# A change to a kernel

A Trainium2 kernel in raw Bass. Each change is traced through the code before it is run; then its result is given, and at the end why.

## The inputs

From the reference program:

~~~python
kernel_name = 'mk_gnn_ffn_d2_gnn_r16_5e4a3f'
~~~

The reference program's inputs, by name, type and shape:

~~~text
x: float32 [3125, 256]
src: int32 [53125]
dst: int32 [53125]
L0_gnn_Wl0: float32 [256, 512]
L0_gnn_bl0: float32 [512]
L0_gnn_Wr0: float32 [256, 512]
L0_gnn_gamma0: float32 [512]
L0_gnn_beta0: float32 [512]
L0_gnn_Wl1: float32 [512, 512]
L0_gnn_bl1: float32 [512]
L0_gnn_Wr1: float32 [512, 512]
L0_gnn_gamma1: float32 [512]
L0_gnn_beta1: float32 [512]
L0_gnn_Wl2: float32 [512, 256]
L0_gnn_bl2: float32 [256]
L0_gnn_Wr2: float32 [512, 256]
L0_gnn_gamma2: float32 [256]
L0_gnn_beta2: float32 [256]
L0_ffn_W_fx: float32 [256, 512]
L0_ffn_b_fx: float32 [512]
L0_ffn_W_x: float32 [256, 512]
L0_ffn_b_x: float32 [512]
L0_ffn_W_slice: float32 [64, 64]
L0_ffn_b_slice: float32 [64]
L0_ffn_W_q: float32 [64, 64]
L0_ffn_W_k: float32 [64, 64]
L0_ffn_W_v: float32 [64, 64]
L0_ffn_W_out: float32 [512, 256]
L0_ffn_b_out: float32 [256]
L0_ffn_temperature: float32 [1, 8, 1, 1]
L1_gnn_W1: float32 [256, 256]
L1_gnn_b1: float32 [256]
L1_gnn_W2: float32 [256, 256]
L1_gnn_b2: float32 [256]
L1_gnn_a: float32 [1]
L1_ffn_Wr: float32 [256, 8]
L1_ffn_br: float32 [8]
L1_ffn_ln_g: float32 [8, 256]
L1_ffn_ln_b: float32 [8, 256]
L1_ffn_W1: float32 [8, 256, 1024]
L1_ffn_b1: float32 [8, 1024]
L1_ffn_W2: float32 [8, 1024, 256]
L1_ffn_b2: float32 [8, 256]
~~~

## The kernel

This version passes the check below. Parts that the changes do not touch are left out, as marked.

~~~python
import concourse.bass as bass
from concourse import mybir
from contextlib import ExitStack, contextmanager
P = 128
N = 3125
EDGES = 53125
F = 256
HID = 512
T = -(-N // P)
TAIL = N - (T - 1) * P
BT = 5
NB = T // BT
BC = BT * P
HB = BC // 2
# ... lines 15 to 33 left out
ALU, ACT, AX = mybir.AluOpType, mybir.ActivationFunctionType, mybir.AxisListType
class Order:
    def __init__(self, eng, sem):
        self.eng, self.sem, self.base, self.n, self.turn, self.per = eng, sem, 0, 0, None, 0
    def mark(self, ins):
        ins.then_inc(self.sem, 1)
        self.n += 1
    def settle(self):
        if self.turn is None:
            self.eng.wait_ge(self.sem, self.base + self.n)
        else:
            self.eng.wait_ge(self.sem, self.turn * self.per + (self.base + self.n))
    @contextmanager
    def loop(self, count, per):
        self.base, self.n = self.base + self.n, 0
        with self.eng.Fori(0, count) as i:
            self.turn, self.per = i, per
            yield i
            assert self.n == per, (self.n, per)
        self.base, self.n, self.turn = self.base + count * per, 0, None
# ... lines 54 to 60 left out
        self.base, self.n, self.turn = self.base + end * per, 0, None
def build(nc, x, src, dst, w, out):
    ctx = ExitStack()
    with ctx:
# ... lines 65 to 70 left out
        def runs(ap, **k):
            return ap.rearrange("p (a b) -> p a b", **k)
# ... lines 73 to 85 left out
        wr = sb("wr", [P, 2048])
        feat = sb("feat", [P, 4, BC])
        late = sb("late", [P, T * P])
        wxs = sb("wxs", [P, 2, HID])
        ident = sb("ident", [P, P])
        ident16 = sb("ident16", [P, P], fp16)
        ones = sb("ones", [P, P])
        ones16 = sb("ones16", [P, P], fp16)
# ... lines 94 to 103 left out
        amax = sb("amax", [P, T])
        sc = sb("sc", [P, 4])
        sc1 = sb("sc1", [1, 4])
        slice_bias = sb("slice_bias", [1, HID])
        chunk = [ring[:, :].bitcast(fp16)[:, q * BT * BC:(q + 1) * BT * BC].rearrange("p (s c) -> p s c", s=BT)
                 for q in range(NB)]
        chunk_flat = [ring[:, :].bitcast(fp16)[:, q * BT * BC:(q + 1) * BT * BC] for q in range(NB)]
        h16 = harena[:, :].bitcast(fp16)
# ... lines 112 to 116 left out
        ps = ctx.enter_context(nc.psum_tensor("ps", [P, 8, 512], fp32))
        ps16 = ps[:, :, :].bitcast(fp16)
# ... lines 119 to 146 left out
        urow = feat[:, 2:4, :].rearrange("p a b -> p (a b)").rearrange("p (t c) -> p t c", c=F)
        stage_rows = runs(harena[:, 6432:6432 + T * F], a=T)
# ... lines 149 to 162 left out
        weight_sum = late[:, 2600:2600 + HID]
        zero_row = harena[0:1, 9728:9728 + HID]
        wout = wl[0:DH, :].rearrange("p (h o) -> p h o", h=HEADS)
        wfx = wr[:, 0:1024].rearrange("p (d c) -> p d c", d=2)
        wconv = [wr[:, 1024 + k * 512:1536 + k * 512].rearrange("p (d c) -> p d c", d=2) for k in range(2)]
        bconv = [late[:, k * F:(k + 1) * F] for k in range(2)]
        slope = late[:, 512:513]
# ... lines 170 to 177 stand in the diff
        evec = late[:, 768:768 + 96]
        xn = runs(tarena[:, T * F:2 * T * F], a=T)
        got = [runs(tarena[:, k * T * F:(k + 1) * T * F], a=T) for k in range(2)]
        w1e = [ring[:, s * 4096:s * 4096 + 2048].rearrange("p (d h) -> p d h", d=2) for s in range(2)]
        w2e = [ring[:, s * 4096 + 2048:(s + 1) * 4096].rearrange("p (k o) -> p k o", k=EK) for s in range(2)]
        hT = [harena[:, s * 2048:(s + 1) * 2048].rearrange("p (k n) -> p k n", k=EK) for s in range(2)]
        xin = [runs(harena[:, 4096 + s * CT * F:4096 + (s + 1) * CT * F], a=CT) for s in range(2)]
        xeT = [runs(harena[:, 5120 + s * 2 * CAP:5120 + (s + 1) * 2 * CAP], a=2) for s in range(2)]
        yrow = [runs(harena[:, 6144 + s * CT * F:6144 + (s + 1) * CT * F], a=CT) for s in range(2)]
# ... lines 187 to 207 left out
        chunk_used = [sem(f"chunk_used{q}") for q in range(NB)]
        wr_in, wl_in, wr1_in, wl1_in, w2_in = map(sem, ("wr_in", "wl_in", "wr1_in", "wl1_in", "w2_in"))
        dve_order, pool_order = sem("dve_order"), sem("pool_order")
        ln_var, ln_std, bn_done = map(sem, ("ln_var", "ln_std", "bn_done"))
        sc_col, sc_row, sc_pow, sc_all, sc_ready = map(sem, ("scale_columns", "scale_across", "scale_power", "scale_spread", "scale_ready"))
        ad_ps, ad_sb = sem("ad_transposed"), sem("ad_copied")
        ad_out = [sem(f"ad_stored{s}") for s in range(2)]
        def fresh(tag, *names):
            return [sem(f"{tag}_{n}") for n in names]
        ent = [fresh(f"in{l}", "rows", "hi", "lo", "tps", "tcopied", "rps", "rdone") for l in range(3)] + [fresh("in3", "rows", "lo", "tps")]
        agg = [fresh(f"agg{l}", "mean", "ops", "odone") for l in range(3)]
        deg, degdone = fresh("agg0", "deg", "degdone")
        ffn_w, conv_w, moe_w = sem("ffn_weights_in"), sem("conv_weights_in"), sem("moe_weights_in")
# ... lines 221 to 228 stand in the diff
        e_in = [sem(f"chunk_rows_in{s}") for s in range(2)]
        w1_in = [sem(f"expert_W1_in{s}") for s in range(2)]
        w2e_in = [sem(f"expert_W2_in{s}") for s in range(2)]
        y_out = [sem(f"chunk_stored{s}") for s in range(2)]
        e_tps, e_xe, e_hps, e_gelu, e_yps, e_y = fresh("expert", "transposed", "inputs", "hidden", "gelus", "outputs", "rows_out")
        gathered = [sem(f"gathered{b}") for b in range(NB)]
        m_x, out_stored = fresh("moe", "x", "out_stored")
        block = ctx.enter_context(nc.Block())
        def nodes(b):
            return bass.ds(b * BC, BC)
        def two(ap):
            return ap.rearrange("p (h c) -> p h c", h=2)
        def three_stages(blocks, first, second, third, third_early=False):
            def turn(t, i):
                first(t, i)
                if third_early and (not isinstance(t, int) or t >= 2):
                    third(t - 2, (i - 2) % BT)
                if not isinstance(t, int) or t >= 1:
                    second(t - 1, (i - 1) % BT)
                if not third_early and (not isinstance(t, int) or t >= 2):
                    third(t - 2, (i - 2) % BT)
            for t in range(BT):
                turn(t, t)
            with blocks as b:
                for i in range(BT):
                    turn(b * BT + i, i)
            if third_early:
                third(T - 2, BT - 2)
            second(T - 1, BT - 1)
# ... lines 258 to 263 stand in the diff
        PASSES = [1, 2, 1]
        FIRST = [0, NB, 3 * NB, 4 * NB]
        @block.sync
        def _(sp):
            sp.wait_ge(filled, 2)
            cut = (P - 1) * EC
            for a, e in ((0, src), (1, dst)):
# ... lines 271 to 285 left out
            for c0 in range(0, SLOTS // P * F, AROW // 2):
                c1 = min(c0 + AROW // 2, SLOTS // P * F)
                sp.dma_start(tok_zero[:, c0:c1], zeros16.bitcast(fp32)[:, 0:c1 - c0]).then_inc(tok_zeroed, 16)
            with sp.Fori(0, NG // LOOK - 1) as i:
                for s in range(LOOK):
                    sp.wait_ge(compared, LOOK * i + (s + 1))
                    sp.dma_start(krow[:, s, :], key_rows[bass.ds(i * (LOOK * GE) + (s + LOOK) * GE, GE)].partition_broadcast(P)).then_inc(krow_in[s], 16)
            sp.wait_ge(scattered, NG * GQ * 16)
            def load_chunks(table, b, done):
                for q in range(NB):
                    sp.wait_ge(chunk_used[q], done)
                    sp.dma_start(chunk_flat[q], table[:, bass.ds(b, 1), q * BT * BC:(q + 1) * BT * BC].rearrange("p o e -> p (o e)")).then_inc(chunk_in[q], 16)
# ... lines 298 to 306 left out
            for q in range(NB):
                sp.wait_ge(chunk_used[q], FIRST[3] + 4 * NB + 1)
            sp.wait_ge(r_act, 2)
            for k0, k1, c0 in ((0, EK, 0), (EK, EK + 2, 64), (EK + 2, EV, 80)):
                sp.dma_start(evec_rows[:, :, k0:k1].rearrange("e p k -> p e k"),
                             evec[:, c0:c0 + EXPERTS * (k1 - k0)].rearrange("p (e k) -> p e k", e=EXPERTS), allow_slow_non_contiguous=True).then_inc(e_vec_out, 16)
# ... lines 313 to 351 left out
        def _(pool):
# ... lines 353 to 374 left out
            nc.gpsimd.tensor_copy(ident16[:, :], ident[:, :]).then_inc(consts_ready, 1)
# ... lines 376 to 392 left out
            pool.wait_ge(chunk_used[NB - 1], FIRST[3] + 1)
# ... lines 394 to 400 left out
            for k in range(2):
                pool.dma_start(wconv[k], w[f"L1_gnn_W{k + 1}"].rearrange("(d p) f -> p d f", p=P)).then_inc(conv_w, 16)
                pool.dma_start(bconv[k], w[f"L1_gnn_b{k + 1}"].partition_broadcast(P)).then_inc(conv_w, 16)
            pool.dma_start(slope, w["L1_gnn_a"].partition_broadcast(P)).then_inc(conv_w, 16)
# ... lines 405 to 410 left out
            with pool.Fori(0, NB) as b:
                for i in range(BT):
                    pool.wait_ge(f_sw, b * BT + (i + 1))
                    pool.wait_ge(f_sum, b * BT + (i + 1))
                    pool.nop(nofuse=True)
                    nc.gpsimd.tensor_tensor(weight_sum, weight_sum, sweight[:, i % 3, :], ALU.add).then_inc(f_sum, 1)
            pool.wait_ge(ffn_w, 16 * 7)
            nc.gpsimd.tensor_tensor(xrows[:, :, :], xrows[:, :, :], bout.unsqueeze(1).to_broadcast([P, T, F]), ALU.add).then_inc(f_bias, 1)
            rows, tps = conv[0:2]
            pool.wait_ge(c_h, NB)
            with pool.Fori(0, NB) as b:
                for i in range(BT):
                    pool.wait_ge(tps, b * BT + (T + i + 1))
                    pool.nop(nofuse=True)
                    nc.gpsimd.tensor_copy(urow[:, i:i + 1, :], rows2[:, bass.ds(b * BT + i, 1), :]).then_inc(rows, 1)
            pool.wait_ge(c_x, 1)
            o.mark(nc.gpsimd.iota(trash_i, pattern=[[0, 1]], base=SLOTS, channel_multiplier=1))
            nc.gpsimd.iota(chunk_no_i, pattern=[[1, CHUNKS]], base=0, channel_multiplier=0).then_inc(r_trash, 1)
            pool.wait_ge(e_xn, T)
            pool.wait_ge(r_dve, 5)
            pool.wait_ge(tok_zeroed, 16 * 3)
            for t in range(T):
                for k in range(2):
                    nc.gpsimd.indirect_dma_start(out=tok_in, out_offset=bass.IndirectOffsetOnAxis(ap=slot_in[:, k, t:t + 1], axis=0),
                                                 in_=xn[:, t, :], in_offset=None).then_inc(tok_sorted, 16)
# ... lines 436 to 442 left out
        def _(act):
            def wait(s, value):
                act.wait_ge(s, value)
                if not isinstance(value, int):
                    act.nop(nofuse=True)
            act.sem_inc(ad_out[0], 16)
            act.sem_inc(ad_out[1], 16)
            act.sem_inc(ad_sb, 1)
            for l in range(3):
                act.sem_inc(ent[l][1], 1)
                act.sem_inc(ent[l][4], 1)
                act.sem_inc(ent[l][6], 1)
# ... lines 455 to 464 left out
            def ln_sqrt(k):
                wait(ln_var, k)
                nc.scalar.activation(ln_s[:, :], ln_r[:, :], ACT.Sqrt).then_inc(ln_std, 1)
            def bn_sqrt(k, n):
                wait(ln_var, k)
                nc.scalar.activation(bn_k[:, 1, 0:n], bn_k[:, 0, 0:n], ACT.Sqrt).then_inc(ln_std, 1)
            def products_done(l, b, fo, nfo):
                _, _, _, _, _, rps, rdone = ent[l]
                wait(rps, b * nfo + (fo + 2))
# ... lines 474 to 477 left out
            wait(vec_in, 16 * 9)
            wait(zeroed, 16 * (NB + 1))
            wait(tok_zeroed, 16 * 3)
            wait(fold_dve, 5)
            rows, hi, lo, tps, tcopied, rps, rdone = ent[0]
            hh, _ = halves(F)
            with act.Fori(0, NB) as b:
                for i in range(BT):
                    wait(rows, b * BT + (i + 1))
                    nc.scalar.activation(hh[:, bass.ds(b * BT + i, 1), :], urow[:, i:i + 1, :], ACT.Copy, scale=LN_SCALE).then_inc(hi, 1)
                wait(tps, b + 2)
                wait(rps, b * 4 + 1)
                nc.scalar.activation(feat[:, 0:2, :], ps[:, 0:4, :].rearrange("p (f k) c -> p f (k c)", f=2)[:, :, 0:BC], ACT.Copy).then_inc(tcopied, 1)
                for fo in range(4):
                    products_done(0, b, fo, 4)
            with act.Fori(0, NB) as b:
                for q in range(NB):
                    store, s = astore[q % 2], q % 2
                    wait(ad_out[s], b * (16 * (3 - s)) + 16 * (q // 2 + 1))
                    for i in range(BT):
                        n = q * BT + i
                        wait(ad_ps, b * (NB * BT) + (n + 1))
                        nc.scalar.activation(store[:, i, :], ps16[:, 6 + n % 2, 0:BC], ACT.Copy).then_inc(ad_sb, 1)
                    wait(ad_sb, b * (NB * BT) + ((q + 1) * BT + 1))
                    act.dma_start(ad[:, q, bass.ds(b * (BT * BC), BT * BC)], store.rearrange("p i c -> p (i c)")).then_inc(ad_out[s], 16)
            bn_sqrt(2, 4)
            for l in (1, 2):
                rows, hi, lo, tps, tcopied, rps, rdone = ent[l]
                nfo = DIMS[l][1]
                hh, _ = halves(HID)
                wait(bn_done, l)
                if l == 1:
                    wait(sc_ready, 1)
                with act.Fori(0, NB) as b:
                    wait(tps, b * BT + 1)
                    wait(rps, b * nfo + 1)
                    for f in range(4):
                        nc.scalar.activation(feat[:, f, :], tfeat[:, f, nodes(b)], ACT.Relu,
                                             bias=bn_k[:, 3, f:f + 1], scale=bn_k[:, 0, f:f + 1]).then_inc(rows, 1)
                    for i in range(BT):
                        wait(tps, b * BT + (i + 2))
                        t = bass.ds(b * BT + i, 1)
                        if l == 1:
                            nc.scalar.activation(hh[:, t, :], ps[:, i % 4:i % 4 + 1, :], ACT.Copy, scale=sc[:, 0:1]).then_inc(hi, 1)
                        else:
                            nc.scalar.activation(stage_rows[:, t, :], ps[:, i % 4:i % 4 + 1, 0:F], ACT.Copy).then_inc(hi, 1)
                    for fo in range(nfo):
                        products_done(l, b, fo, nfo)
                if l == 2:
                    hh, _ = halves(F)
                    wait(sc_ready, 2)
                    with act.Fori(0, T) as t:
                        nc.scalar.activation(hh[:, bass.ds(t, 1), :], stage_rows[:, bass.ds(t, 1), :], ACT.Copy, scale=sc[:, 0:1]).then_inc(tcopied, 1)
                bn_sqrt(2 + l, nfo)
            rows, lo, tps = ent[3]
            wait(bn_done, 3)
            with act.Fori(0, NB) as b:
                wait(tps, b * BT + 1)
                for f in range(2):
                    nc.scalar.activation(feat[:, f, :], tfeat[:, f, nodes(b)], ACT.Relu,
# ... lines 538 to 544 stand in the diff
                wait(tps, b * BT + (base + BT + i + 1))
                nc.scalar.activation(columns, ps[:, bank, 0:F].rearrange("p (f c) -> p f c", f=2), ACT.Copy).then_inc(tcp, 1)
            def f_copy(t, i):
                wait(f_tps, t + 1)
                nc.scalar.activation(feat[:, 0:2, i * P:(i + 1) * P], ps[:, 7, 0:F].rearrange("p (f c) -> p f c", f=2), ACT.Copy).then_inc(f_tcp, 1)
            def f_exps(t, i):
                wait(f_sub, t + 2)
                nc.scalar.activation(logit[:, i % 3, :], logit[:, i % 3, :], ACT.Exp).then_inc(f_exp, 1)
            def f_weights(t, i):
                wait(f_used, t + (BT + 1))
                nc.scalar.activation(tfeat[:, :, bass.ds(t * P, P)], ps[:, 2 + i % 2, :].rearrange("p (k c) -> p k c", k=4), ACT.Copy).then_inc(f_swc, 1)
            three_stages(act.Fori(1, NB), f_copy, f_exps, f_weights)
            wait(f_dve, 6)
            nc.scalar.activation(att, att, ACT.Exp, scale=DH ** -0.5).then_inc(f_act, 1)
            wait(f_swc, T + 2)
            with act.Fori(0, NB) as b:
                for i in range(BT):
# ... lines 562 to 586 stand in the diff
                    transposed_copy(b, i, r_tps, r_tcp, i % 2, feat[:, 0:2, i * P:(i + 1) * P])
            ln_sqrt(8)
            wait(r_dve, 1)
            nc.scalar.activation(gate2, gate2, ACT.Exp).then_inc(r_act, 1)
            wait(r_pe, 1)
            nc.scalar.activation(evec, ps[:, 6, 0:96], ACT.Copy).then_inc(r_act, 1)
            with act.Fori(0, CHUNKS // 2) as g:
                for s in range(2):
                    for k in range(EK):
                        wait(e_hps, g * (2 * EK) + (s * EK + k + 1))
                        nc.scalar.activation(hT[s][:, k, :], ps[:, k % 4, 0:CAP], ACT.Gelu, bias=evc[s][:, k:k + 1]).then_inc(e_gelu, 1)
        @block.vector
        def _(dve):
# ... lines 600 to 602 left out
            for s in (ent[0][2], ent[1][2], ent[2][2], ent[3][1], degdone):
                dve.sem_inc(s, 1)
            for l in range(3):
                dve.sem_inc(agg[l][0], 1)
                dve.sem_inc(agg[l][2], 1)
            def step(ins):
                o.mark(ins)
                o.settle()
# ... lines 611 to 630 left out
            V.reciprocal(rtemp[0:1, :], temp_row).then_inc(fold_dve, 1)
# ... lines 632 to 661 left out
            def normalized(dst_ap, t, rows=xrows):
                return V.tensor_scalar(dst_ap, rows[:, bass.ds(t, 1), :].rearrange("p o c -> p (o c)"), ln_mv[:, bass.ds(t, 1), 0], ln_r[:, bass.ds(t, 1)],
                                       ALU.subtract, ALU.mult)
            def half_scale(k, cols):
                V.tensor_reduce(sc[:, 2:3], amax[:, 0:cols], AX.X, ALU.max).then_inc(sc_col, 1)
                dve.wait_ge(sc_row, k)
                step(V.tensor_reduce(sc1[:, 0:1], ps[0:1, 7, 0:P], AX.X, ALU.max))
                step(V.tensor_scalar(sc1[:, 1:2], sc1[:, 0:1], 1e-30, None, ALU.max))
                V.tensor_scalar(sc1[:, 2:3].bitcast(i32), sc1[:, 1:2].bitcast(i32), 0x7F800000, None, ALU.bitwise_and).then_inc(sc_pow, 1)
                dve.wait_ge(sc_all, k)
                step(V.tensor_scalar(sc[:, 1:2], ps[:, 7, P:P + 1], 2.0 ** -13, None, ALU.mult))
                V.reciprocal(sc[:, 0:1], sc[:, 1:2]).then_inc(sc_ready, 1)
# ... lines 674 to 693 left out
            rows, hi, lo, tps, tcopied, rps, rdone = ent[0]
            hh, hl = halves(F)
# ... lines 696 to 709 left out
            for l in range(3):
# ... lines 711 to 757 left out
                V.tensor_tensor(bn_k[:, 3, 0:nfo], vec[l][:, 2, 0:nfo], bn_k[:, 1, 0:nfo], ALU.subtract).then_inc(bn_done, 1)
                if l == 0:
# ... lines 760 to 764 left out
                    rows, hi, lo, tps, tcopied, rps, rdone = ent[1]
                    hh, hl = halves(HID)
                    dve.wait_ge(sc_ready, 1)
                    for k, n in ((0, 3), (1, 2)):
                        dve.wait_ge(ad_out[k], 16 * (n * NB + 1))
                    with dve.Fori(0, NB) as b:
                        for i in range(BT):
                            dve.wait_ge(hi, b * BT + (i + 2))
                            t = bass.ds(b * BT + i, 1)
                            V.scalar_tensor_tensor(out=hl[:, t, :], in0=ps[:, i % 4:i % 4 + 1, :], scalar=sc[:, 0:1], in1=hh[:, t, :],
                                                   op0=ALU.mult, op1=ALU.subtract).then_inc(lo, 1)
                elif l == 1:
                    rows, hi, lo, tps, tcopied, rps, rdone = ent[2]
                    with dve.Fori(0, NB) as b:
                        for i in range(BT):
                            dve.wait_ge(hi, b * BT + (i + 2))
                            V.tensor_reduce(amax[:, bass.ds(b * BT + i, 1)], ps[:, i % 4, 0:F], AX.X, ALU.max,
                                            apply_absolute_value=True).then_inc(lo, 1)
                    dve.wait_ge(lo, T + 1)
                    half_scale(2, T)
                    hh, hl = halves(F)
                    dve.wait_ge(sc_ready, 2)
                    with dve.Fori(0, T) as t:
                        dve.wait_ge(tcopied, t + 2)
                        V.scalar_tensor_tensor(out=hl[:, bass.ds(t, 1), :], in0=stage_rows[:, bass.ds(t, 1), :], scalar=sc[:, 0:1],
                                               in1=hh[:, bass.ds(t, 1), :], op0=ALU.mult, op1=ALU.subtract).then_inc(lo, 1)
                else:
                    rows, lo, tps = ent[3]
                    with dve.Fori(0, NB) as b:
                        for i in range(BT):
                            dve.wait_ge(tps, b * BT + (i + 2))
                            t = bass.ds(b * BT + i, 1)
                            V.tensor_tensor(xrows[:, t, :], ps[:, i % 4:i % 4 + 1, 0:F], xrows[:, t, :], ALU.add).then_inc(lo, 1)
            H8 = "p (h g) -> p h g"
# ... lines 799 to 804 stand in the diff
            dve.wait_ge(chunk_used[NB - 1], FIRST[3] + 1)
            V.memset(zero_row, 0.0).then_inc(f_zero, 1)
            layernorm_stats(5)
            def f_normal(t, i):
                dve.wait_ge(f_used, t + 1)
                normalized(urow[:, i, :], t).then_inc(f_rows, 1)
            def f_shift(t, i):
# ... lines 812 to 814 left out
                step(V.tensor_reduce(hmax[:, s, :], logit[:, s, :].rearrange(H8, h=HEADS), AX.X, ALU.max))
                V.tensor_tensor(logit[:, s, :].rearrange(H8, h=HEADS), logit[:, s, :].rearrange(H8, h=HEADS),
                                hmax[:, s, :].unsqueeze(2).to_broadcast([P, HEADS, G]), ALU.subtract).then_inc(f_sub, 1)
# ... lines 818 to 835 left out
            V.reciprocal(rnorm, rnorm).then_inc(f_dve, 1)
# ... lines 837 to 846 left out
            V.tensor_tensor(a4, lg4, hmax[0:DH, 0, :].unsqueeze(2).to_broadcast([DH, HEADS, G]), ALU.subtract).then_inc(f_dve, 1)
            dve.wait_ge(f_act, 1)
            step(V.tensor_reduce(hsum[0:DH, 0, :], a4, AX.X, ALU.add))
            step(V.reciprocal(hrec[0:DH, 0, :], hsum[0:DH, 0, :]))
            V.tensor_tensor(a4, a4, hrec[0:DH, 0, :].unsqueeze(2).to_broadcast([DH, HEADS, G]), ALU.mult).then_inc(f_dve, 1)
# ... lines 852 to 857 left out
                half = slice(k * DH, (k + 1) * DH)
                V.tensor_copy(pmat[half, :, :].rearrange("p k o -> p (k o)"), ps[half, 3 + 2 * k:5 + 2 * k, :].rearrange("p k c -> p (k c)")).then_inc(f_dve, 1)
            dve.wait_ge(f_bias, 1)
            with dve.Fori(0, NB) as b:
                for i in range(BT):
                    dve.wait_ge(f_rps, b * BT + (BT + i + 1))
                    t = bass.ds(b * BT + i, 1)
# ... lines 865 to 912 stand in the diff
                            ins = V.scalar_tensor_tensor(out=zrows[:, i, :], in0=ps[:, i, 0:F], scalar=rdeg[:, i:i + 1], in1=bconv[c // 2],
                                                         op0=ALU.mult, op1=ALU.add)
                            if i < BT - 1:
                                o.mark(ins)
                        ins.then_inc(c_read, 1)
                        dve.wait_ge(c_read, b + (c * NB + 2))
                        if c == 3:
                            for i in range(BT):
                                o.mark(normalized(urows[:, i, :], b * BT + i))
                            o.settle()
                            step(V.tensor_tensor(zrows, zrows, urows, ALU.add))
# ... lines 924 to 929 stand in the diff
            dve.wait_ge(c_x, NB)
            layernorm_stats(7)
            with o.loop(NB, BT) as b:
                for i in range(BT + 2):
                    if i < BT:
                        dve.wait_ge(r_tps, b * BT + (i + 1))
                        normalized(urow[:, i, :], b * BT + i).then_inc(r_rows, 1)
                        o.mark(normalized(rows2[:, bass.ds(b * BT + i, 1), :].rearrange("p o c -> p (o c)"), b * BT + i))
                    if i >= 2:
                        dve.wait_ge(r_lg, b * BT + (i - 1))
                        V.tensor_copy(lgt[:, bass.ds(b * BT + i - 2, 1), :].rearrange("p o e -> p (o e)"), ps[:, 2 + i % 2, 0:EXPERTS]).then_inc(r_lgc, 1)
            o.settle()
            layernorm_stats(8, rows2)
            with dve.Fori(0, T) as t:
                normalized(xn[:, bass.ds(t, 1), :].rearrange("p o c -> p (o c)"), t, rows2).then_inc(e_xn, 1)
# ... lines 945 to 957 left out
            V.tensor_tensor(gate2, top2, top1, ALU.subtract).then_inc(r_dve, 1)
# ... lines 959 to 1031 left out
        def _(pe):
            M = nc.tensor.matmul
            pe.sem_inc(ent[3][2], 1)
            for l in range(3):
                pe.sem_inc(ent[l][3], 1)
                pe.sem_inc(ent[l][5], 1)
            for l in range(3):
                pe.sem_inc(agg[l][1], 1)
# ... lines 1040 to 1052 left out
            M(ps[:, 7, 0:HEADS], ones[0:1, :], rtemp[0:1, :], start=True, stop=True).then_inc(fold_pe, 1)
# ... lines 1054 to 1060 left out
            def products(l, b, nfi, nfo, weights):
                _, _, _, _, _, rps, rdone = ent[l]
# ... lines 1063 to 1070 left out
            rows, hi, lo, tps, tcopied, rps, rdone = ent[0]
            pe.wait_ge(wr_in, 16)
            pe.wait_ge(fold_dve, 5)
            with pe.Fori(0, NB) as b:
                pe.wait_ge(rows, b * BT + BT)
                pe.wait_ge(tcopied, b + 1)
                for i in range(BT):
                    for f in range(2):
                        c = i * P
                        ins = nc.tensor.transpose(ps[:, 2 * f + c // 512, c % 512:c % 512 + P], urow[:, i, f * P:(f + 1) * P], ident[:, :])
                ins.then_inc(tps, 1)
                pe.wait_ge(tcopied, b + 2)
                products(0, b, 2, 4, wr2)
            def aggregate(l, b, k, width, at_rows=None):
                n = b * PASSES[l] + (FIRST[l] + k)
                hh, hl = halves(width)
                pe.wait_ge(agg[l][0], b * (2 * PASSES[l]) + (2 * k + 1))
                if l == 0:
# ... lines 1089 to 1111 stand in the diff
                                    ins = M(ps[:, 2 * f + h, 0:HB], part[:, t, (2 * k + f) * P:(2 * k + f + 1) * P], chunk[q][:, s, h * HB:(h + 1) * HB],
                                            start=(t == 0 and part is hh), stop=(t == T - 1 and part is hl))
                    ins.then_inc(chunk_used[q], 1)
            def mean_products(l, b, nfi, nfo):
                mean, ops, odone = agg[l]
                pe.wait_ge(mean, (b + 1) * (2 * PASSES[l]) + 1)
                if l == 0:
                    pe.wait_ge(degdone, b + 2)
                    pe.wait_ge(ad_sb, (b + 1) * (NB * BT) + 1)
                for fo in range(nfo):
                    pe.wait_ge(odone, b * nfo + (fo if fo >= 2 else 1))
                    k = 4 + 2 * (fo % 2)
                    for h in range(2):
                        for d in range(nfi):
                            ins = M(ps[:, k + h, 0:HB], wl2[:, d, fo * P:(fo + 1) * P], feat[:, d, h * HB:(h + 1) * HB],
                                    start=(d == 0), stop=(d == nfi - 1))
                    ins.then_inc(ops, 1)
            def half_scale(k):
                pe.wait_ge(sc_col, k)
                M(ps[0:1, 7, 0:P], sc[:, 2:3], ident[:, :], start=True, stop=True).then_inc(sc_row, 1)
                pe.wait_ge(sc_pow, k)
                M(ps[:, 7, P:P + 1], ones[0:1, :], sc1[:, 2:3], start=True, stop=True).then_inc(sc_all, 1)
# ... lines 1134 to 1142 left out
            rows, hi, lo, tps, tcopied, rps, rdone = ent[1]
            pe.wait_ge(wr1_in, 16)
            pe.wait_ge(sc_ready, 1)
            with pe.Fori(0, NB) as b:
                pe.wait_ge(rows, b * 4 + 4)
                for i in range(BT):
                    pe.wait_ge(lo, b * BT + (2 if i == 4 else 1))
                    for f in range(4):
                        ins = nc.tensor.transpose(ps[:, i % 4, f * P:(f + 1) * P], feat[:, f, i * P:(i + 1) * P], ident[:, :])
                    ins.then_inc(tps, 1)
                products(1, b, 4, 4, wr2)
            pe.wait_ge(lo, T + 1)
# ... lines 1155 to 1160 left out
            rows, hi, lo, tps, tcopied, rps, rdone = ent[2]
# ... lines 1162 to 1176 left out
            rows, lo, tps = ent[3]
# ... lines 1178 to 1219 left out
            M(ps[0:DH, 6, :], ones[:, 0:DH], weight_sum, start=True, stop=True).then_inc(f_pe, 1)
# ... lines 1221 to 1249 left out
            for h in range(HEADS):
                c = (h // 2) * F
                ins = M(ps[:, 3 + 2 * (h % 2) + c // 512, c % 512:c % 512 + F], outT[:, (h // 2) * P:(h // 2 + 1) * P], wout[:, h, :], start=True, stop=True)
            ins.then_inc(f_pe, 1)
            pe.wait_ge(f_dve, 11)
            with pe.Fori(0, NB) as b:
                for i in range(BT):
                    pe.wait_ge(f_slot, b * BT + (i + 1))
                    pe.wait_ge(f_x, b * BT + (2 if i == 4 else 1))
                    for k in range(4):
                        ins = M(ps[:, i % 4, 0:F], feat[:, k, i * P:(i + 1) * P], pmat[:, k, :], start=(k == 0), stop=(k == 3))
                    ins.then_inc(f_rps, 1)
            def turned(b, i, rows, tps, tcp, base=0):
                pe.wait_ge(rows, b * BT + (base + i + 1))
                pe.wait_ge(tcp, b * BT + (base + max(i - 1, 0) + 1))
                for f in range(2):
# ... lines 1266 to 1290 stand in the diff
                        pe.wait_ge(chunk_in[q], b * 16 + 16 * (FIRST[3] + c * NB + 1))
                        for s in range(BT):
# ... lines 1293 to 1300 stand in the diff
            with pe.Fori(0, NB) as b:
                for i in range(BT + 1):
                    if i < BT:
                        turned(b, i, r_rows, r_tps, r_tcp)
                    if i >= 1:
                        j = i - 1
                        pe.wait_ge(r_tcp, b * BT + (j + 2))
                        pe.wait_ge(r_lgc, b * BT + (max(j - 1, 0) + 1))
                        for d in range(2):
                            M(ps[:, 2 + j % 2, 0:EXPERTS], feat[:, d, j * P:(j + 1) * P], wroute[:, d, :], start=(d == 0), stop=False)
                        M(ps[:, 2 + j % 2, 0:EXPERTS], ones[0:1, :], broute, start=False, stop=True).then_inc(r_lg, 1)
            nc.tensor.transpose(ps[:, 6, 0:96], evec_in, ident[0:96, 0:96]).then_inc(r_pe, 1)
            pe.wait_ge(r_dve, 2)
            flat = picked.rearrange("p t e -> p (t e)")
            M(ps[:, 4, 0:T * EXPERTS], tri[:, :], flat, start=True, stop=True)
            M(ps[:, 5, 0:T * EXPERTS], ones[:, :], flat, start=True, stop=True).then_inc(r_pe, 1)
# ... lines 1317 to 1324 left out
            def hidden(xe, gelu, wi, s):
                pe.wait_ge(w1_in[s], wi)
                pe.wait_ge(e_xe, xe)
                for k in range(EK):
                    if k >= 4:
                        pe.wait_ge(e_gelu, gelu + (k - 3))
# ... lines 1331 to 1333 left out
            def outputs(gelu, y, wi, s):
                pe.wait_ge(w2e_in[s], wi)
                pe.wait_ge(e_gelu, gelu)
# ... lines 1337 to 1371 left out
~~~

## The check

Each version is built for the chip and then run in the instruction-level simulator with its race detector on. The run must end, and the outputs must be finite and agree with the reference within bounds. A version can fail by a data race, a semaphore race, a deadlock, NaN or inf, wrong values, a read of memory that it has not written, or a refusal by the build. The simulator fills memory that was never written with NaN and refuses most reads of bytes that still belong to an earlier tile.

## Change 1, to the kernel above

~~~diff
--- before.py
+++ after.py
@@ -170,8 +170,12 @@
         rdeg = late[:, 520:520 + BT]
         rows2 = tarena[:, 0:T * F].rearrange("p (t c) -> p t c", t=T)
         zrows, negrows, urows = (runs(tarena[:, (T + k * BT) * F:(T + (k + 1) * BT) * F], a=BT) for k in range(3))
-        hh1 = h16[:, 0:T * (F + 2)].rearrange("p (t c) -> p t c", t=T)
-        hl1 = h16[:, T * (F + 2):T * (F + 2) + T * F].rearrange("p (t c) -> p t c", t=T)
+        conv_halves = []
+        for k in range(2):
+            c0 = k * T * (2 * F + 2)
+            conv_halves.append((runs(h16[:, c0:c0 + T * (F + 2)], a=T), runs(h16[:, c0 + T * (F + 2):c0 + T * (2 * F + 2)], a=T)))
+        wsquare = late[:, 530:532]
+        wnorm = late[:, 532:534]
         wroute = late[:, 600:600 + 2 * EXPERTS].rearrange("p (d e) -> p d e", d=2)
         broute = late[0:1, 616:616 + EXPERTS]
         evec_in = late[0:96, 640:640 + P]
@@ -221,8 +225,9 @@
         f_zero, f_rows, f_tps, f_tcp, f_lg, f_sub, f_exp, f_sw, f_used, f_swc = fresh(
             "ffn", "zeros", "rows", "transposed", "copied", "logits", "shifted", "exps", "weights", "weights_used", "weightsT_copied")
         f_pe, f_dve, f_act, f_bias, f_sum, f_slot, f_rps, f_x = fresh("ffn", "pe", "dve", "act", "bias_added", "weights_summed", "slots_filled", "out_rows", "x")
-        conv = fresh("conv_entry", "rows", "transposed", "copied", "products", "staged", "largest")
-        c_ones, c_hi, c_lo, c_read, c_max, c_h, c_x = fresh("conv", "ones", "hi", "lo", "sums_read", "largest", "hidden", "x")
+        conv = fresh("conv_entry", "rows", "transposed", "copied", "products", "hi", "lo")
+        c_ones, c_square, c_norm, c_sum, c_deg, c_hi, c_read, c_h, c_x = fresh(
+            "conv", "ones", "squares", "norms", "squares_summed", "degrees", "hi", "sums_read", "hidden", "x")
         r_rows, r_tps, r_tcp, r_lg, r_lgc = fresh("route", "rows", "transposed", "copied", "logits", "logits_copied")
         r_dve, r_pe, r_act, r_trash = fresh("route", "dve", "pe", "act", "trash")
         e_vec_out, tok_zeroed, e_xn, tok_sorted = fresh("expert", "vectors_stored", "rows_zeroed", "rows", "rows_sorted")
@@ -258,6 +263,8 @@
             if not third_early:
                 third(T - 2, BT - 2)
             third(T - 1, BT - 1)
+        def nothing(t, i):
+            pass
         def before(i):
             return 2 if i >= 1 else 1
         DIMS = [(2, 4), (4, 4), (4, 2)]
@@ -538,7 +545,7 @@
                                          bias=bn_k[:, 3, f:f + 1], scale=bn_k[:, 0, f:f + 1]).then_inc(rows, 1)
             act.sem_inc(f_tcp, 1)
             act.sem_inc(f_swc, 2)
-            for s in (conv[2], conv[4], r_tcp, e_gelu):
+            for s in (conv[2], r_tcp, e_gelu):
                 act.sem_inc(s, 1)
             ln_sqrt(5)
             def transposed_copy(b, i, tps, tcp, bank, columns, base=0):
@@ -562,25 +569,28 @@
                     wait(f_rps, b * BT + (i + 1))
                     nc.scalar.activation(feat[:, :, i * P:(i + 1) * P], tfeat[:, :, bass.ds(b * BC + i * P, P)], ACT.Copy).then_inc(f_slot, 1)
             ln_sqrt(6)
+            wait(c_sum, 1)
+            nc.scalar.activation(wnorm, ps[:, 7, 200:202], ACT.Sqrt, scale=float(F)).then_inc(c_norm, 1)
             def conv_rows(k):
-                _, tps, tcp, xps, stage, _ = conv
-                with act.Fori(0, NB) as b:
-                    for i in range(BT + 1):
-                        if i < BT:
-                            transposed_copy(b, i, tps, tcp, i % 2, feat[:, 0:2, i * P:(i + 1) * P], k * T)
-                        if i >= 1:
-                            wait(xps, b * BT + (k * T + i))
-                            nc.scalar.activation(stage_rows[:, bass.ds(b * BT + i - 1, 1), :], ps[:, 2 + (i - 1) % 2, 0:F].unsqueeze(1), ACT.Copy).then_inc(stage, 1)
+                _, tps, tcp, xps, hi, _ = conv
+                def copy(t, i):
+                    wait(tps, t + (k * T + BT + 1))
+                    nc.scalar.activation(feat[:, 0:2, i * P:(i + 1) * P], ps[:, i % 2, 0:F].rearrange("p (f c) -> p f c", f=2), ACT.Copy).then_inc(tcp, 1)
+                def high(t, i):
+                    wait(xps, t + (k * T + 1))
+                    nc.scalar.activation(conv_halves[0][0][:, bass.ds(t, 1), 0:F], ps[:, 2 + i % 2, 0:F].unsqueeze(1), ACT.Copy, scale=sc[:, 0:1]).then_inc(hi, 1)
+                wait(sc_ready, 3 + k)
+                three_stages(act.Fori(1, NB), copy, high, nothing)
             for c in range(4):
+                if c == 0:
+                    wait(c_ones, 2)
                 if c % 2 == 0:
                     conv_rows(c // 2)
-                wait(sc_ready, 3 + c)
-                if c == 0:
-                    wait(c_ones, 1)
-                else:
-                    wait(chunk_used[NB - 1], FIRST[3] + c * NB + 1)
-                with act.Fori(0, T) as t:
-                    nc.scalar.activation(hh1[:, bass.ds(t, 1), 0:F], stage_rows[:, bass.ds(t, 1), :], ACT.Copy, scale=sc[:, 0:1]).then_inc(c_hi, 1)
+                    with act.Fori(0, NB) as b:
+                        wait(c_deg, b + (c * NB + 1))
+                        for i in range(BT):
+                            nc.scalar.activation(conv_halves[1][0][:, bass.ds(b * BT + i, 1), 0:F], ps[:, i, 0:F].unsqueeze(1),
+                                                 ACT.Copy, scale=rdeg[:, i:i + 1]).then_inc(c_hi, 1)
             ln_sqrt(7)
             with act.Fori(0, NB) as b:
                 for i in range(BT):
@@ -799,6 +809,7 @@
             dve.sem_inc(f_sub, 1)
             dve.sem_inc(f_x, 1)
             dve.sem_inc(c_read, 1)
+            dve.sem_inc(conv[5], 1)
             dve.sem_inc(r_lgc, 1)
             dve.sem_inc(e_y, 2)
             dve.wait_ge(ent[3][1], T + 1)
@@ -865,48 +876,54 @@
                     V.tensor_tensor(xrows[:, t, :], ps[:, i % 4:i % 4 + 1, 0:F], xrows[:, t, :], ALU.add).then_inc(f_x, 1)
             dve.wait_ge(f_x, T + 1)
             layernorm_stats(6)
-            V.memset(hh1[:, :, F:F + 2], 1.0).then_inc(c_ones, 1)
-            def conv_largest(k, b, i):
-                dve.wait_ge(conv[4], b * BT + (k * T + i + 2))
-                V.tensor_reduce(amax[:, bass.ds(b * BT + i, 1)], stage_rows[:, bass.ds(b * BT + i, 1), :].rearrange("p o c -> p (o c)"), AX.X, ALU.max,
-                                apply_absolute_value=True).then_inc(conv[5], 1)
-            with dve.Fori(0, NB) as b:
-                for i in range(BT + 2):
-                    if i < BT:
-                        dve.wait_ge(conv[1], b * BT + (i + 1))
-                        normalized(urow[:, i, :], b * BT + i).then_inc(conv[0], 1)
-                    if i >= 2:
-                        conv_largest(0, b, i - 2)
+            for hh, _ in conv_halves:
+                V.memset(hh[:, :, F:F + 2], 1.0).then_inc(c_ones, 1)
             dve.wait_ge(conv_w, 16 * 5)
+            for k in range(2):
+                V.scalar_tensor_tensor(out=late[:, 1024:1536], in0=wr[:, 1024 + k * 512:1536 + k * 512], scalar=1.0, in1=wr[:, 1024 + k * 512:1536 + k * 512],
+                                       op0=ALU.mult, op1=ALU.mult, accum_out=wsquare[:, k:k + 1]).then_inc(c_square, 1)
+                dve.wait_ge(c_square, k + 1)
+            dve.wait_ge(c_norm, 1)
+            step(V.tensor_copy(amax[:, 0:1], wnorm[:, 0:1]))
+            half_scale(3, 1)
+            def conv_normal(t, i):
+                dve.wait_ge(conv[1], t + 1)
+                normalized(urow[:, i, :], t).then_inc(conv[0], 1)
+            def conv_low(k):
+                hh, hl = conv_halves[0]
+                def low(t, i):
+                    dve.wait_ge(conv[4], t + (k * T + 1))
+                    V.scalar_tensor_tensor(out=hl[:, bass.ds(t, 1), :], in0=ps[:, 2 + i % 2, 0:F].unsqueeze(1), scalar=sc[:, 0:1],
+                                           in1=hh[:, bass.ds(t, 1), 0:F], op0=ALU.mult, op1=ALU.subtract).then_inc(conv[5], 1)
+                return low
+            dve.wait_ge(sc_ready, 3)
+            three_stages(dve.Fori(1, NB), conv_normal, nothing, conv_low(0))
             for c in range(4):
                 if c == 2:
-                    with dve.Fori(0, NB) as b:
-                        for i in range(BT):
-                            conv_largest(1, b, i)
-                if c % 2 == 0:
-                    dve.wait_ge(conv[5], T * (c // 2 + 1))
-                else:
-                    dve.wait_ge(c_max, NB * (c // 2 + 1))
-                half_scale(3 + c, T)
-                dve.wait_ge(sc_ready, 3 + c)
-                with dve.Fori(0, T) as t:
-                    dve.wait_ge(c_hi, t + (c * T + 1))
-                    V.scalar_tensor_tensor(out=hl1[:, bass.ds(t, 1), :], in0=stage_rows[:, bass.ds(t, 1), :], scalar=sc[:, 0:1],
-                                           in1=hh1[:, bass.ds(t, 1), 0:F], op0=ALU.mult, op1=ALU.subtract).then_inc(c_lo, 1)
-                with o.loop(NB, {0: 6, 1: 8, 2: 6, 3: 15}[c]) as b:
+                    step(V.tensor_scalar(amax[:, :], amax[:, :], wnorm[:, 1:2], None, ALU.mult))
+                    half_scale(4, T)
+                    dve.wait_ge(sc_ready, 4)
+                    three_stages(dve.Fori(1, NB), nothing, nothing, conv_low(1))
+                with o.loop(NB, {0: 5, 1: 9, 2: 5, 3: 15}[c]) as b:
                     blk = bass.ds(b * BT, BT)
                     dve.wait_ge(chunk_used[NB - 1], b + (FIRST[3] + c * NB + 2))
                     step(V.tensor_scalar(rdeg, ps[:, 0:BT, F], 1.0, None, ALU.max))
-                    step(V.reciprocal(rdeg, rdeg))
                     if c % 2 == 0:
+                        dve.nop(nofuse=True)
+                        V.reciprocal(rdeg, rdeg).then_inc(c_deg, 1)
+                        dve.wait_ge(c_deg, b + (c * NB + 1))
+                    else:
+                        step(V.reciprocal(rdeg, rdeg))
+                    if c % 2 == 0:
+                        hh, hl = conv_halves[1]
                         for i in range(BT):
-                            ins = V.tensor_scalar(stage_rows[:, bass.ds(b * BT + i, 1), :].rearrange("p o c -> p (o c)"), ps[:, i, 0:F],
-                                                  rdeg[:, i:i + 1], sc[:, 1:2], ALU.mult, ALU.mult)
+                            dve.wait_ge(c_hi, b * BT + (c // 2 * T + i + 1))
+                            t = bass.ds(b * BT + i, 1)
+                            ins = V.scalar_tensor_tensor(out=hl[:, t, :], in0=ps[:, i, 0:F].unsqueeze(1), scalar=rdeg[:, i:i + 1], in1=hh[:, t, 0:F],
+                                                         op0=ALU.mult, op1=ALU.subtract)
                             if i < BT - 1:
                                 o.mark(ins)
                         ins.then_inc(c_read, 1)
-                        dve.wait_ge(c_read, b + (c * NB + 2))
-                        V.tensor_reduce(amax[:, blk], stage_rows[:, blk, :], AX.X, ALU.max, apply_absolute_value=True).then_inc(c_max, 1)
                     else:
                         step(V.tensor_scalar(rdeg, rdeg, sc[:, 1:2], None, ALU.mult))
                         for i in range(BT):
@@ -924,6 +941,8 @@
                         step(V.tensor_scalar(negrows, zrows, 0.0, slope, ALU.min, ALU.mult))
                         if c == 1:
                             V.scalar_tensor_tensor(out=rows2[:, blk, :], in0=zrows, scalar=0.0, in1=negrows, op0=ALU.max, op1=ALU.add).then_inc(c_h, 1)
+                            dve.wait_ge(c_h, b + 1)
+                            o.mark(V.tensor_reduce(amax[:, blk], rows2[:, blk, :], AX.X, ALU.max, apply_absolute_value=True))
                         else:
                             step(V.scalar_tensor_tensor(out=zrows, in0=zrows, scalar=0.0, in1=negrows, op0=ALU.max, op1=ALU.add))
                             V.tensor_tensor(xrows[:, blk, :], xrows[:, blk, :], zrows, ALU.add).then_inc(c_x, 1)
@@ -1089,23 +1108,19 @@
                     pe.wait_ge(agg[0][2], b * 4 + 1)
                 for q in range(NB):
                     pe.wait_ge(chunk_in[q], n * 16 + 16)
-                    if l == 0:
-                        for i in range(BT):
-                            m = q * BT + i
-                            pe.wait_ge(ad_sb, b * (NB * BT) + (m if m >= 2 else 1))
-                            for s in range(BT):
-                                ins = nc.tensor.transpose(ps16[:, 6 + m % 2, s * P:(s + 1) * P], chunk[q][:, s, i * P:(i + 1) * P], ident16[:, :])
-                            ins.then_inc(ad_ps, 1)
-                        if q == 0:
-                            pe.wait_ge(degdone, b + 1)
-                        for s in range(BT):
-                            for h in range(2):
-                                ins = M(ps[:, 4 + h, 0:HB], ones16[:, :], chunk[q][:, s, h * HB:(h + 1) * HB],
-                                        start=(q == 0 and s == 0), stop=(q == NB - 1 and s == BT - 1))
-                        if q == NB - 1:
-                            ins.then_inc(deg, 1)
                     for s in range(BT):
                         t = q * BT + s
+                        if l == 0:
+                            pe.wait_ge(ad_sb, b * (NB * BT) + (t if t >= 2 else 1))
+                            for j in range(BT):
+                                ins = nc.tensor.transpose(ps16[:, 6 + t % 2, j * P:(j + 1) * P], chunk[q][:, j, s * P:(s + 1) * P], ident16[:, :])
+                            ins.then_inc(ad_ps, 1)
+                            if t == 0:
+                                pe.wait_ge(degdone, b + 1)
+                            for h in range(2):
+                                ins = M(ps[:, 4 + h, 0:HB], ones16[:, :], chunk[q][:, s, h * HB:(h + 1) * HB], start=(t == 0), stop=(t == T - 1))
+                            if t == T - 1:
+                                ins.then_inc(deg, 1)
                         for f in range(2):
                             for part in (hh, hl):
                                 for h in range(2):
@@ -1266,25 +1281,29 @@
                     ins = nc.tensor.transpose(ps[:, i % 2, f * P:(f + 1) * P], urow[:, i, f * P:(f + 1) * P], ident[:, :])
                 ins.then_inc(tps, 1)
             def conv_rows(k):
-                rows, tps, tcp, xps, stage, _ = conv
-                with pe.Fori(0, NB) as b:
-                    for i in range(BT + 1):
-                        if i < BT:
-                            turned(b, i, rows, tps, tcp, k * T)
-                        if i >= 1:
-                            j = i - 1
-                            pe.wait_ge(tcp, b * BT + (k * T + j + 2))
-                            pe.wait_ge(stage, b * BT + (k * T + max(j - 1, 0) + 1))
-                            for d in range(2):
-                                ins = M(ps[:, 2 + j % 2, 0:F], feat[:, d, j * P:(j + 1) * P], wconv[k][:, d, :], start=(d == 0), stop=(d == 1))
-                            ins.then_inc(xps, 1)
+                rows, tps, tcp, xps, _, lo = conv
+                def turn(t, i):
+                    pe.wait_ge(rows, t + (k * T + 1))
+                    pe.wait_ge(tcp, t + (k * T + 2 - before(i)))
+                    for f in range(2):
+                        ins = nc.tensor.transpose(ps[:, i % 2, f * P:(f + 1) * P], urow[:, i, f * P:(f + 1) * P], ident[:, :])
+                    ins.then_inc(tps, 1)
+                def product(t, i):
+                    pe.wait_ge(tcp, t + (k * T + 2))
+                    pe.wait_ge(lo, t + (k * T + 2 - before(i)))
+                    for d in range(2):
+                        ins = M(ps[:, 2 + i % 2, 0:F], feat[:, d, i * P:(i + 1) * P], wconv[k][:, d, :], start=(d == 0), stop=(d == 1))
+                    ins.then_inc(xps, 1)
+                three_stages(pe.Fori(1, NB), turn, product, nothing)
             pe.wait_ge(f_x, T + 1)
-            pe.wait_ge(conv_w, 16 * 5)
+            pe.wait_ge(c_square, 2)
+            M(ps[:, 7, 200:202], ones[:, :], wsquare, start=True, stop=True).then_inc(c_sum, 1)
             for c in range(4):
+                hh, hl = conv_halves[c % 2]
                 if c % 2 == 0:
+                    half_scale(3 + c // 2)
                     conv_rows(c // 2)
-                half_scale(3 + c)
-                pe.wait_ge(c_lo, (c + 1) * T)
+                    pe.wait_ge(conv[5], (c // 2 + 1) * T + 1)
                 with pe.Fori(0, NB) as b:
                     pe.wait_ge(c_read, b + (c * NB + 1))
                     for q in range(NB):
@@ -1293,8 +1312,8 @@
                             t = q * BT + s
                             for i in range(BT):
                                 lhs = chunk[q][:, s, i * P:(i + 1) * P]
-                                M(ps[:, i, 0:F + 1], lhs, hh1[:, t, 0:F + 1], start=(t == 0), stop=False)
-                                ins = M(ps[:, i, 0:F], lhs, hl1[:, t, :], start=False, stop=(t == T - 1))
+                                M(ps[:, i, 0:F + 1], lhs, hh[:, t, 0:F + 1], start=(t == 0), stop=False)
+                                ins = M(ps[:, i, 0:F], lhs, hl[:, t, :], start=False, stop=(t == T - 1))
                         ins.then_inc(chunk_used[q], 1)
             pe.wait_ge(moe_w, 16 * 5)
             pe.wait_ge(c_read, 4 * NB + 1)
~~~

### Trace

1. Hunks in order.
- Views: `conv_halves[0/1]` in `h16`, plus `wsquare` (late 530:532) and `wnorm` (late 532:534).
- Semaphores: `c_square`, `c_norm`, `c_sum`, `c_deg` are added, and `conv[4]`/`conv[5]` become hi/lo. `nothing` is added.
- ACT: the seed of `conv[4]` is dropped. There is a Sqrt from bank 7 cols 200:202. Conv rows go through `three_stages`, and the hi halves for even c come from banks 0..4.
- DVE: `conv[5]` is seeded. There are two ones memsets, the squares, a scale from norms, the lo halves, a `c_deg` handshake, and a row maximum into `amax` for c==1.
- PE, l==0: adjacency transposes and degree matmuls are regrouped per s.
- PE, conv: norm matmul, staged rows, and halves chosen by c%2.

2. Views. A pair takes 25·258 + 25·256 = 12850 fp16, so k=1 ends at 25700 fp16, which is 12850 words. `stage_rows` already reaches 12832. The declaration of `harena` is left out, so the last 18 words cannot be judged. `rdeg` is 520:525 and `wroute` starts at 600, so 530:534 meets no printed view. The users of late 1024:1536 are partly left out.

3. Norm chain. Each square pass increments `c_square`, and DVE waits for k+1. PE waits for 2 and writes bank 7 cols 200:202. ACT waits `c_sum` 1 and writes `wnorm`. DVE waits `c_norm` 1 before copying to `amax[:, 0:1]`. `half_scale(3, 1)` then uses bank 7 cols 0:129, after ACT has read. The bound sqrt(F)·‖W‖ covers a normalized row, and the scale is still a power of two. This chain closes.

4. l==0 regroup. For t = 0..24 the wait is `ad_sb` ≥ max(t,1) past the base, the transposes use bank 6+t%2, and `ad_ps` gets one increment each, as before with m. The degree start is at t==0 and the stop at t==24. Banks 4/5 are separate from the aggregate's 0..3. Values are unchanged. ACT counts 25 per block either way.

5. Conv rows: can the pipeline hang or overwrite? `conv[2]` and `conv[5]` start at 1.
- `turn(0)`: tcp ≥ 1, passes. `turn(1)`: ≥ 1. `turn(5)`, i=0: ≥ 6, so copy 4 is done, which used bank 0.
- `product(5)`: lo ≥ 6, so low 4 is done, which used bank 2. `product(3)`: lo ≥ 3, so low 1 is done on bank 3.
- PE runs turn(t) then product(t-1). DVE runs normal(t) then low(t-2). ACT runs copy(t) then high(t-2).
- For t=6, product(5) needs low(4). That needs high(4), which follows copy(6), which needs turn(6), already issued. There is no cycle.
- Reuse of a `feat` slot by copy(t) follows high(t-3), whose xps wait shows product t-3 done.
The last trip t=24 ends with lo = 26, and PE waits `T + 1` = 26 for c=0. For k=1 it ends at 51, and PE waits 2·25+1 = 51.

6. Even c, c=0. DVE increments `c_deg` and waits b+1, giving 1..5. ACT waits the same and reads bank i scaled by `rdeg`. DVE then reads bank i only after `c_hi` ≥ 5b+i+1, so the two do not meet in a bank. PE waits `c_read` before rewriting banks 0..4. DVE marks are 1 + 4 = 5, matching the constant.

7. Odd c, c=1. Marks: clamp 1, reciprocal 2, rescale 3, four sums 7, slope 8, and the new `o.mark(V.tensor_reduce(amax[:, blk], ...))` makes 9, matching 9. Its input `rows2` is guarded by `dve.wait_ge(c_h, b + 1)`. Who waits for its output?
- Blocks 0..3: the next block's first `step` settles on a count that includes the earlier reduce.
- Block 4 (b=4) writes `amax[:, 20:25]` as the body's last instruction. `Order.loop` then updates `base` and `n` and issues no wait.
- The next DVE code is the `if c == 2:` branch: `step(V.tensor_scalar(amax[:, :], amax[:, :], wnorm[:, 1:2], None, ALU.mult))`. `step` marks the instruction and settles after it, not before it.
So the multiply reads and rewrites columns 20:25 with no wait on the reduce. The last wait passed was `c_h` ≥ 5, which lies before the reduce. The VectorE page of the Trainium skill says a consecutive DVE read-after-write without a semaphore is not safe despite the DRAIN, and has measured stale reads. Contrast the router loop, which is followed by `o.settle()`. This access pair is unordered on every schedule.

8. `c_deg` at c=2. Increments come only in even passes, so 5 remain after c=0, and b=0 of c=2 makes 6. DVE waits `b + (c * NB + 1)` = 11, and ACT waits 11 too. No other increment of this new name is printed. DVE would therefore stand for ever. This is a second fault, later in the run than step 7: `half_scale(4, T)`, conv rows 1 and a first aggregation block lie between.

9. Reuse of halves. ACT's conv rows for k=1 overwrite `conv_halves[0]` after `sc_ready` 4, which DVE reaches only past c=1's last `chunk_used` wait. PE's reads are over by then.

10. Weighing. Two faults stand: the unsettled `amax` reduce between the c=1 loop and the c=2 multiply, and the unreachable count 11 on `c_deg`. Both are independent of timing. The race comes first in execution, and a race detector should report it at the multiply, before the hang is reached. The hang is the alternative if that same-engine pair is not reported. The forecast is a data race.

Verdict before the run: it fails with a data race (chance of passing: 3 in 100).

### Result

The version failed with a data race.

~~~text
RaceCondition: Single-core race (core 0)
READ(amax) without proper synchronization with prior op WRITE(amax) which is DVE instruction #1453, but this READ is only synchronized with DVE instructions through #1452.
Prior Instruction I-5187 : DVE TensorReduce out=[dt.float32@amax_set:R[DVE_tmp_5190][[25, 128], [1, 5]]] in=[dt.float32@tarena_set:R[DVE_tmp_5181][[12800, 128], [256, 5], [1, 256]]] op=AluOpType.max axis=AxisListType.X apply_absolute_value=True  update:S[dve_order]++1
Current Instruction I-5194 : DVE TensorScalarPtr out=[dt.float32@amax_set:[[25, 128], [1, 25]]] in=[dt.float32@amax_set:[[25, 128], [1, 25]], dt.float32@late_set+533:[[3200, 128], [1, 1]]] op0=AluOpType.mult reverse0=False op1=AluOpType.bypass reverse1=False apply_transpose=False is_tensor_scalar_addr=False is_scalar_tensor_tensor=False is_tensor_tensor_scan=False negate_second_output=False  update:S[dve_order]++1
~~~

## Trying a fix

Step 7 found this race: instruction #1453 is its `amax[:, blk]` reduce (I-5187, five columns), and I-5194 is the 25-column multiply by `wnorm[:, 1:2]`, synchronized only through #1452. Step 8's unreachable count 11 on `c_deg` lies behind it and needs mending too.

~~~diff
--- before.py
+++ after.py
@@ -588,5 +588,5 @@
                     conv_rows(c // 2)
                     with act.Fori(0, NB) as b:
-                        wait(c_deg, b + (c * NB + 1))
+                        wait(c_deg, b + (c // 2 * NB + 1))
                         for i in range(BT):
                             nc.scalar.activation(conv_halves[1][0][:, bass.ds(b * BT + i, 1), 0:F], ps[:, i, 0:F].unsqueeze(1),
@@ -901,4 +901,5 @@
             for c in range(4):
                 if c == 2:
+                    o.settle()
                     step(V.tensor_scalar(amax[:, :], amax[:, :], wnorm[:, 1:2], None, ALU.mult))
                     half_scale(4, T)
@@ -912,5 +913,5 @@
                         dve.nop(nofuse=True)
                         V.reciprocal(rdeg, rdeg).then_inc(c_deg, 1)
-                        dve.wait_ge(c_deg, b + (c * NB + 1))
+                        dve.wait_ge(c_deg, b + (c // 2 * NB + 1))
                     else:
                         step(V.reciprocal(rdeg, rdeg))
~~~

After the loop, `o.settle()` waits for every mark on `dve_order`, the last reduce included, before the multiply. It adds no mark, so the loop counts stay 5, 9, 5 and 15. The `c_deg` waits become 1 to 5 and 6 to 10, matching one increment per even-pass block on both engines. The second convolution now runs for the first time, so an ordering fault there or a scale out of bounds remains the main risk. Chance of passing: 85 in 100.

The patched version failed with a data race.

~~~text
RaceCondition: Single-core race (core 0)
WRITE(harena) without proper synchronization with prior op READ(harena) which is PE instruction #10445, but this WRITE is only synchronized with PE instructions through #10415.
Prior Instruction I-9023 :  PE Matmult out=[dt.float32@ps_set+2048:[[4096, 128], [1, 256]]] in=[dt.float16@harena_set+19812:[[25728, 128], [1, 256]], dt.float16@ring_set+1792:[[16384, 128], [1, 128]]] start_tensor_calc=False stop_tensor_calc=False tile_size=(128, 128) tile_position=(0, 0) 
Current Instruction I-919 :  PL Iota wait:S[conv_x]>=1 out=[dt.int32@harena_set+9920:[[12864, 128], [1, 1]]] pattern=[[0, 1]] base=8192 channel_multiplier=1  update:S[pool_order]++1
~~~

### A second try, on top of the first

The first try's faults are gone: the run passes the `amax` multiply and the `c_deg` waits, and another fault that they hid now shows. Pool's `iota(trash_i, ...)` (I-919) writes `harena` word 9920 after `pool.wait_ge(c_x, 1)`. PE's read (I-9023) starts at fp16 element 19812, word 9906, and its 256 values run to word 10033, so they cover 9920. The old halves ended at fp16 12850, word 6425. The `conv_halves` views of the change put the second pair on words 6425 to 12849, still read in pass c=3. That pass raises `c_x` once per block, so count 1 leaves four blocks' matmuls to come. Pool must wait for count `NB`: the last increment follows the last block's `chunk_used`. `chunk_no_i` follows the same wait.

~~~diff
--- before.py
+++ after.py
@@ -431,5 +431,5 @@
                     pool.nop(nofuse=True)
                     nc.gpsimd.tensor_copy(urow[:, i:i + 1, :], rows2[:, bass.ds(b * BT + i, 1), :]).then_inc(rows, 1)
-            pool.wait_ge(c_x, 1)
+            pool.wait_ge(c_x, NB)
             o.mark(nc.gpsimd.iota(trash_i, pattern=[[0, 1]], base=SLOTS, channel_multiplier=1))
             nc.gpsimd.iota(chunk_no_i, pattern=[[1, CHUNKS]], base=0, channel_multiplier=0).then_inc(r_trash, 1)
~~~

DVE raises `c_x` for a block only after waiting for that block's last `chunk_used`, so count 5 orders every read of the halves before both iotas. Nothing printed makes the convolution wait for Pool at this point, and DVE itself waits for `NB`, so no cycle is seen. The remaining risk is a left-out tile in the upper words of `harena` with an early writer, or values that miss the bounds. Chance of passing: 84 in 100.

The patched version passed the check.

The run confirms that the last race is gone; the patched version was not run on a chip. The three mends cure their faults together, and no run tested the `c_deg` hunks alone. The higher count is needed, since each block of c=3 reads the second halves again. It gives up the overlap of Pool's iotas with the later blocks of c=3.

## Why change 1 failed

The VectorE page of the Trainium skill gives the deciding rule: the DRAIN alone does not make a same-engine read-after-write safe; stale reads were measured on trn2, and a semaphore or one intervening DVE op each removed them. Neither stood between the last reduce and the multiply, so a chip could take stale maxima for the last five columns (not run). Before the change, the row maxima raised `conv[5]` or `c_max`, and `half_scale` came only after a wait for their full count.

The second race has its own rule: a wait that frees bytes must come after the last read of them, directly or through another wait. Of `harena`, the matmuls of pass c=3 formerly read only `hh1` and `hl1`, which end below the iota's word. The `stage_rows` over that word were last read before c=3's first block, so `c_x` 1 was enough. Since the change, the halves on that word are read until the last block.

The trace in hindsight. The forecast was right. Step 7 decided it: "`step` marks the instruction and settles after it, not before it". Its columns 20:25, nine marks and last `c_h` wait of 5 recount correctly.

Step 10's "Two faults stand" is false: the first try's run showed a third, Pool's early write into the second pair of halves. Step 9 looked at the reuse of `conv_halves[0]` alone and did not ask who writes the words of `conv_halves[1]` next. The place of `trash_i` is not printed; the message of that run gave it.

Step 5's "ACT runs copy(t) then high(t-2)" is false: `high` is the second stage given to `three_stages`, so ACT runs copy(t) then high(t-1), and high(4) follows copy(5), not copy(6). There is still no cycle, since copy(5) needs only turn(5), which PE has issued before product(5).

Step 2 left the end of `harena` open. The same message prints a row of 25728 fp16, and the second pair ends at 25700, so it fits.

Step 8's count holds in the code: five increments plus one give 6 at c=2, while both engines wait for 11. No run reached that wait unmended. In the patched version `c // 2 * NB + 1` gives 6 there.

To carry over. When a marked DVE write is added as the last instruction of a loop body, check what waits for the final trip, because the next trip's settle covers only the earlier ones. When a semaphore is incremented in alternate passes only, count its waits by those passes. When a buffer moves onto bytes that others reuse, check that the next writer waits for its last reader.
